# A change to a kernel

A Trainium2 kernel in raw Bass. Each change is traced through the code before it is run; then its result is given, and at the end why.

## The inputs

From the reference program:

~~~python
kernel_name = 'mk_flamingo_gated_d2_seqx_r8_975eb1'
~~~

The reference program's inputs, by name, type and shape:

~~~text
x: float32 [8, 128, 128]
ctx_1024: float32 [8, 128, 128]
g_xattn: float32 [2]
g_ffn: float32 [2]
L0_xattn_w_q: float32 [128, 128]
L0_xattn_b_q: float32 [128]
L0_xattn_w_k: float32 [128, 128]
L0_xattn_b_k: float32 [128]
L0_xattn_w_v: float32 [128, 128]
L0_xattn_b_v: float32 [128]
L0_xattn_w_o: float32 [128, 128]
L0_xattn_b_o: float32 [128]
L0_ffn_w_gate: float32 [512, 128]
L0_ffn_w_up: float32 [512, 128]
L0_ffn_w_down: float32 [128, 512]
L1_xattn_Wq: float32 [128, 128]
L1_xattn_bq: float32 [128]
L1_xattn_Wk: float32 [128, 128]
L1_xattn_bk: float32 [128]
L1_xattn_Wv: float32 [128, 128]
L1_xattn_bv: float32 [128]
L1_xattn_Wo: float32 [128, 128]
L1_xattn_bo: float32 [128]
L1_ffn_Wg: float32 [16, 128]
L1_ffn_We_gate: float32 [16, 64, 128]
L1_ffn_We_up: float32 [16, 64, 128]
L1_ffn_We_down: float32 [16, 128, 64]
L1_ffn_Ws_gate: float32 [256, 128]
L1_ffn_Ws_up: float32 [256, 128]
L1_ffn_Ws_down: float32 [128, 256]
L1_ffn_Wsg: float32 [1, 128]
~~~

## The kernel

This version passes the check below. Parts that the changes do not touch are left out, as marked.

~~~python
from contextlib import ExitStack
import numpy as np
import concourse.bass as bass
from concourse import mybir
F32 = mybir.dt.float32
BF16 = mybir.dt.bfloat16
ALU = mybir.AluOpType
ACT = mybir.ActivationFunctionType
AX = mybir.AxisListType
B, S, D = 8, 128, 128
H, DK = 16, 8
NG, NQ = 4, 4
QW = 32
VW = DK + 1
INNER = 512
KEYS = 8
HALF = 4
NE, HID, SHARED = 16, 64, 256
NR = NE + 1
NC = (NE * HID + SHARED) // 128
SCALE = float(DK) ** -0.5
EPS = 1e-5
QMIN = 1e-5
MAGIC = 1.5 * 2.0 ** 23
MASKED = -1e30
A_WQ, A_WK, A_WV, A_WO, A_ID = 0, 512, 1024, 1152, 1280
A_BQ, A_BK, A_BV, A_GX, A_GF = 1408, 1412, 1416, 1417, 1419
A_COLS = 1421
L_WQ, L_WK, L_WV, L_WO, L_MK, L_MV = (128 * k for k in range(6))
L_BQ, L_BK, L_BV = 768, 769, 770
L_COLS = 771
def build(nc, x, ctxT, aw, rows, fw, lw, sel, ew, out):
    es = ExitStack()
    with es:
        def sb(name, shape, dt=F32):
            return es.enter_context(nc.sbuf_tensor(name, shape, dt))
        def sem(name):
            return es.enter_context(nc.semaphore(name))
        bank = [es.enter_context(nc.psum_tensor(f"bank{i}", [128, 512], F32)) for i in range(8)]
        x_all = sb("x_all", [128, B * D])
        cT = sb("cT", [128, B * S])
        a = sb("a", [128, A_COLS])
        bo = sb("bo", [1, 2 * D])
        ones_row = sb("ones_row", [1, S])
        ones_sq = sb("ones_sq", [128, 128])
        maskb = sb("maskb", [128, 128], BF16)
        identb = sb("identb", [128, 128], BF16)
# ... lines 48 to 51 left out
        tg = sb("tg", [128, 4])
# ... lines 53 to 56 left out
        rstd = sb("rstd", [128, B])
        ident = a[:, A_ID:A_ID + 128]
        vaug = sb("vaug", [128, B * H * VW])
        xn = sb("xn", [128, 2, D])
        xnT = sb("xnT", [128, 2, S])
        kT = sb("kT", [128, 2, NG * S])
        qT = sb("qT", [128, 2, NG * S])
        mx = sb("mx", [128, 2, NQ, NG])
        sx = sb("sx", [128, NQ, NG * S])
        pr = sb("pr", [128, NQ, NG * S])
        pT = sb("pT", [128, 2, NG * S])
        rl = sb("rl", [128, H])
        on = sb("on", [128, D])
        oT = sb("oT", [128, S])
# ... lines 71 to 87 left out
        f_ht = sb("f_ht", [128, INNER])
        f_hq = sb("f_hq", [128, 2, INNER], BF16)
        f_hqT = sb("f_hqT", [128, 2, INNER], BF16)
        W = HALF * 128
        kb = sb("kb", [128, 2, W])
        vb = sb("vb", [128, 2, W])
        n3 = sb("n3", [128, 2, W])
        nT3 = sb("nT3", [128, 2, W])
        q3 = sb("q3", [128, 2, W])
        m3 = sb("m3", [128, 2, HALF * H])
        s3 = sb("s3", [128, 2, W])
        p3 = sb("p3", [128, 2, W])
        l3 = sb("l3", [128, 2, HALF * H])
        pT3 = sb("pT3", [128, 2, W])
        o3 = sb("o3", [128, 2, W])
        oT3 = sb("oT3", [128, 2, W])
        n4 = sb("n4", [128, 2, W])
        nT4 = sb("nT4", [128, 2, W])
        lg = sb("lg", [128, B, NR])
# ... lines 107 to 117 left out
        wr1 = sb("wr1", [128, B, NR])
        wr2 = sb("wr2", [128, B, NR])
        wT = sb("wT", [3 * NR, B * S], BF16)
        e_sil = sb("e_sil", [128, 2, W])
        e_t = sb("e_t", [128, 2, W])
        e_h = sb("e_h", [128, 2, W])
        names = """ld_x ld_c ld_a ld_r ld_f ld_l ld_s ld_e stored ident_ok const_ok gates_ok v_proj v_ok
            ln_stats ln_mv ln_ve ln_rstd
            a_xn a_xT a_xTs a_K a_ks a_Q a_qs a_S a_mx a_sub a_exp a_T a_Ts a_PV a_rl a_on a_OT a_OTs a_y a_res
            w_abs w_sum w_mean w_clip w_scale w_deq w_r32 w_clipd w_q
            f_xstep f_xqr f_xqTp f_xqTs f_gp f_up f_silr f_hr f_hstep f_htr f_hqr f_hTp f_hTs f_yp f_res
            k3p k3s v3p v3s n3r t3p t3s q3p q3s s3p m3r s3r p3r l3r r3r pt3p pt3s o3p o3r ot3p ot3s y3p x3r
            n4r t4p t4s lgp lgs r_top r_two r_rest r_chosen r_le r_ex r_exc r_den r_rden r_wt r_split wTp wTs
            e_Gp e_gp e_up e_silr e_tr e_hr e_yp e_res""".split()
        sm = {n: sem(n) for n in names}
        block = es.enter_context(nc.Block())
        def tok(t, n, w=128):
            return t[:, bass.ts(n, w)]
        STEPS1 = 6
        STEPS2 = 5
        @block.sync
        def _(sp):
            sp.dma_start(x_all[:, :], x).then_inc(sm["ld_x"], 16)
            sp.dma_start(a[:, :], aw).then_inc(sm["ld_a"], 16)
            sp.dma_start(fws[:, :], fw).then_inc(sm["ld_f"], 16)
            sp.dma_start(ews[:, :], ew).then_inc(sm["ld_e"], 16)
            for s in range(2):
                sp.wait_ge(sm["e_res"], s + 1)
                sp.dma_start(out[:, s * W:(s + 1) * W], x_all[:, s * W:(s + 1) * W]).then_inc(sm["stored"], 16)
            sp.wait_ge(sm["stored"], 32)
        @block.gpsimd
        def _(pool):
            nc.gpsimd.memset(identb[:, :], 0.0).then_inc(sm["ident_ok"], 1)
            nc.gpsimd.memset(maskb[:, :], 0.0).then_inc(sm["ident_ok"], 1)
            pool.wait_ge(sm["ident_ok"], 2)
            nc.gpsimd.affine_select(out=identb[:, :], in_=identb[:, :], compare_op=ALU.not_equal, fill=1.0,
                                    base=0, pattern=[[-1, 128]], channel_multiplier=1).then_inc(sm["ident_ok"], 1)
            nc.gpsimd.affine_select(out=maskb[:, :], in_=maskb[:, :], compare_op=ALU.is_ge, fill=MASKED,
                                    base=0, pattern=[[-1, 128]], channel_multiplier=1).then_inc(sm["ident_ok"], 1)
            nc.gpsimd.memset(ones_row[:, :], 1.0).then_inc(sm["const_ok"], 1)
            nc.gpsimd.memset(ones_sq[:, :], 1.0).then_inc(sm["const_ok"], 1)
            nc.gpsimd.memset(mhalf[:, :], -0.5).then_inc(sm["const_ok"], 1)
            nc.gpsimd.memset(top2[:, :, :], 3e38).then_inc(sm["const_ok"], 1)
            pool.wait_ge(sm["const_ok"], 4)
            def rstd_of(r):
                pool.wait_ge(sm["ln_mv"], 8 * (r + 1))
                nc.gpsimd.tensor_scalar(ve[:, :], mv[:, :].rearrange("p (b t) -> p b t", t=2)[:, :, 1], EPS, None,
                                        ALU.add).then_inc(sm["ln_ve"], 1)
                pool.wait_ge(sm["ln_ve"], r + 1)
                nc.gpsimd.tensor_tensor(rstd[:, :], ve[:, :], mhalf[:, :], ALU.pow).then_inc(sm["ln_rstd"], 1)
            rstd_of(0)
            pool.wait_ge(sm["w_scale"], 1)
            for m in range(3):
                nc.gpsimd.tensor_scalar(fq32[:, bass.ts(m, INNER)], fws[:, bass.ts(m, INNER)], fscale[:, m:m + 1],
                                        MAGIC, ALU.mult, ALU.add).then_inc(sm["w_r32"], 1)
            for m in range(3):
                pool.wait_ge(sm["w_r32"], m + 1)
                nc.gpsimd.tensor_scalar(fqc[:, bass.ts(m, INNER)], fq32[:, bass.ts(m, INNER)], MAGIC, 1.0,
                                        ALU.subtract, ALU.min).then_inc(sm["w_clipd"], 1)
            for m in range(3):
                pool.wait_ge(sm["w_clipd"], m + 1)
                nc.gpsimd.tensor_scalar(fq[:, m, :], fqc[:, bass.ts(m, INNER)], -1.0, None,
                                        ALU.max).then_inc(sm["w_q"], 1)
            rstd_of(1)
            rstd_of(2)
            rstd_of(3)
        @block.scalar
        def _(act):
            act.dma_start(cT[:, :], ctxT).then_inc(sm["ld_c"], 16)
            act.dma_start(bo[:, :], rows).then_inc(sm["ld_r"], 16)
            act.dma_start(lws[:, :], lw).then_inc(sm["ld_l"], 16)
            act.dma_start(sels[:, :], sel).then_inc(sm["ld_s"], 16)
            act.wait_ge(sm["ld_a"], 16)
            nc.scalar.activation(tg[:, :], a[:, A_GX:A_GX + 4], ACT.Tanh).then_inc(sm["gates_ok"], 1)
            def xT_copy(n, u):
                act.wait_ge(sm["a_xT"], n + 1)
                nc.scalar.activation(xnT[:, u, :], bank[6][:, 0:S], ACT.Copy).then_inc(sm["a_xTs"], 1)
            def oT_copy(n):
                act.wait_ge(sm["a_OT"], n + 1)
                nc.scalar.activation(oT[:, :], bank[7][:, 256:384], ACT.Identity,
                                     bias=a[:, A_BV:A_BV + 1]).then_inc(sm["a_OTs"], 1)
            def attn(n, first, last, un):
                def exp(j):
                    act.wait_ge(sm["a_sub"], 4 * n + j + 1)
                    if not first:
                        act.wait_ge(sm["a_T"], 4 * n + j - 3)
                    nc.scalar.activation(pr[:, j, :], sx[:, j, :], ACT.Exp, scale=SCALE).then_inc(sm["a_exp"], 1)
                def pT_copy(j):
                    act.wait_ge(sm["a_T"], 4 * n + j + 1)
                    if not first or j >= 2:
                        act.wait_ge(sm["a_PV"], 4 * n + j - 1)
                    nc.scalar.activation(pT[:, j % 2, :], bank[4 + j % 2][:, :], ACT.Copy).then_inc(sm["a_Ts"], 1)
                if not last:
                    xT_copy(n + 1, un)
                if not first:
                    oT_copy(n - 1)
                exp(0)
                exp(1)
                pT_copy(0)
                exp(2)
                pT_copy(1)
                exp(3)
                pT_copy(2)
                pT_copy(3)
            xT_copy(0, 0)
            attn(0, True, False, 1)
            with act.Fori(0, B // 2 - 1) as i:
                attn(2 * i + 1, False, False, 0)
                attn(2 * i + 2, False, False, 1)
            attn(B - 1, False, True, 0)
            oT_copy(B - 1)
            def xqT_copy(n, u):
                act.wait_ge(sm["f_xqTp"], n + 1)
                nc.scalar.activation(f_xqT[:, u, :], bank[0][:, :].bitcast(BF16)[:, 0:S], ACT.Copy).then_inc(sm["f_xqTs"], 1)
            def ffn(n, u, last):
                if not last:
                    xqT_copy(n + 1, 1 - u)
                act.wait_ge(sm["f_gp"], n + 1)
                act.wait_ge(sm["f_xstep"], STEPS1 * n + 4)
                nc.scalar.activation(f_sil[:, u, :], bank[1 + u][:, :], ACT.Silu,
                                     scale=f_deq[:, u, 0:1]).then_inc(sm["f_silr"], 1)
                act.wait_ge(sm["f_hstep"], STEPS2 * n + 4)
                nc.scalar.activation(f_ht[:, :], f_h[:, u, :], ACT.Identity,
                                     scale=f_ah[:, u, 2:3]).then_inc(sm["f_htr"], 1)
                act.wait_ge(sm["f_hTp"], n + 1)
                nc.scalar.activation(f_hqT[:, u, :], bank[5][:, :].bitcast(BF16)[:, 0:INNER], ACT.Copy).then_inc(sm["f_hTs"], 1)
# ... lines 244 to 284 left out
        def _(dve):
            V = nc.vector
            def aggregate(r):
                dve.wait_ge(sm["ln_stats"], B * (r + 1))
                for b in range(B):
                    V.bn_aggr(mv[:, 2 * b:2 * b + 2], stats[:, 6 * b:6 * b + 6]).then_inc(sm["ln_mv"], 1)
                dve.wait_ge(sm["ln_mv"], B * (r + 1))
                dve.wait_ge(sm["ln_rstd"], r + 1)
            def normalize(dst, n):
                return V.tensor_scalar(dst, tok(x_all, n), mv[:, bass.ds(2 * n, 1)], rstd[:, bass.ds(n, 1)],
                                       ALU.subtract, ALU.mult)
            dve.wait_ge(sm["ld_x"], 16)
            for b in range(B):
                V.bn_stats(stats[:, 6 * b:6 * b + 6], x_all[:, b * D:(b + 1) * D]).then_inc(sm["ln_stats"], 1)
            aggregate(0)
            normalize(xn[:, 0, :], 0).then_inc(sm["a_xn"], 1)
            va = vaug[:, :].rearrange("p (n e) -> p n e", e=VW)
            V.memset(va[:, :, DK:VW], 1.0).then_inc(sm["v_ok"], 1)
            for s in range(2):
                dve.wait_ge(sm["v_proj"], s + 1)
                V.tensor_copy(va[:, s * HALF * H:(s + 1) * HALF * H, 0:DK],
                              bank[4 + s][:, :].rearrange("p (n e) -> p n e", e=DK)).then_inc(sm["v_ok"], 1)
            def bias_bc(col):
                return a[:, col:col + NG].unsqueeze(2).to_broadcast([128, NG, S])
            def k_copy(n, u):
                dve.wait_ge(sm["a_K"], n + 1)
                V.tensor_tensor(kT[:, u, :].rearrange("p (g t) -> p g t", g=NG),
                                bank[6][:, :].rearrange("p (g t) -> p g t", g=NG), bias_bc(A_BK),
                                ALU.add).then_inc(sm["a_ks"], 1)
            def q_copy(n, u):
                dve.wait_ge(sm["a_Q"], n + 1)
                V.tensor_tensor(qT[:, u, :].rearrange("p (g t) -> p g t", g=NG),
                                bank[6][:, :].rearrange("p (g t) -> p g t", g=NG), bias_bc(A_BQ),
                                ALU.add).then_inc(sm["a_qs"], 1)
            def heads_out(n):
                o = bank[7][:, 0:H * VW].rearrange("p (h e) -> p h e", e=VW)
                dve.wait_ge(sm["a_PV"], 4 * n + 4)
                V.reciprocal(rl[:, :], o[:, :, DK]).then_inc(sm["a_rl"], 1)
                dve.wait_ge(sm["a_rl"], n + 1)
                V.tensor_tensor(on[:, :].rearrange("p (h e) -> p h e", e=DK), o[:, :, 0:DK],
                                rl[:, :].unsqueeze(2).to_broadcast([128, H, DK]), ALU.mult).then_inc(sm["a_on"], 1)
            def residual(n):
                dve.wait_ge(sm["a_y"], n + 1)
                V.scalar_tensor_tensor(tok(x_all, n), bank[7][:, 384:512], tg[:, 0:1], tok(x_all, n),
                                       ALU.mult, ALU.add).then_inc(sm["a_res"], 1)
                dve.wait_ge(sm["a_res"], n + 1)
                V.bn_stats(tok(stats, n, 6), tok(x_all, n)).then_inc(sm["ln_stats"], 1)
            def attn(n, u, first, last):
                def top(j):
                    dve.wait_ge(sm["a_S"], 4 * n + j + 1)
                    V.tensor_reduce(mx[:, u, j, :], bank[j][:, :].rearrange("p (g k) -> p g k", g=NG), AX.X,
                                    ALU.max).then_inc(sm["a_mx"], 1)
                def sub(j):
                    dve.wait_ge(sm["a_mx"], 4 * n + j + 1)
                    if not first:
                        dve.wait_ge(sm["a_exp"], 4 * n + j - 3)
                    V.tensor_tensor(sx[:, j, :].rearrange("p (g k) -> p g k", g=NG),
                                    bank[j][:, :].rearrange("p (g k) -> p g k", g=NG),
                                    mx[:, u, j, :].unsqueeze(2).to_broadcast([128, NG, S]),
                                    ALU.subtract).then_inc(sm["a_sub"], 1)
                if not last:
                    normalize(xn[:, 1 - u, :], n + 1).then_inc(sm["a_xn"], 1)
                if not first:
                    heads_out(n - 1)
                top(0)
                top(1)
                sub(0)
                if not last:
                    k_copy(n + 1, 1 - u)
                top(2)
                sub(1)
                if not first:
                    residual(n - 1)
                top(3)
                sub(2)
                sub(3)
                if not last:
                    q_copy(n + 1, 1 - u)
            dve.wait_ge(sm["ld_a"], 16)
            k_copy(0, 0)
            q_copy(0, 0)
            dve.wait_ge(sm["gates_ok"], 1)
            attn(0, 0, True, False)
            dve.wait_ge(sm["ld_f"], 16)
            V.tensor_reduce(fabs[:, :], fws[:, :].rearrange("p (m n) -> p m n", m=3), AX.X, ALU.add,
                            apply_absolute_value=True).then_inc(sm["w_abs"], 1)
# ... lines 371 to 377 left out
            V.tensor_scalar(fdeq[:, 2:3], fclip[:, 2:3], 1.0 / 127.0, tg[:, 2:3], ALU.mult, ALU.mult)\
                .then_inc(sm["w_deq"], 1)
            with dve.Fori(0, B // 2 - 1) as i:
                attn(2 * i + 1, 1, False, False)
                attn(2 * i + 2, 0, False, False)
            attn(B - 1, 1, False, True)
            heads_out(B - 1)
            dve.wait_ge(sm["ld_l"], 16)
            for s in range(2):
# ... lines 387 to 413 left out
            def ffn_residual(n, u):
                dve.wait_ge(sm["f_yp"], n + 1)
                V.scalar_tensor_tensor(tok(x_all, n), bank[6][:, 0:D], f_ah[:, u, 3:4], tok(x_all, n),
                                       ALU.mult, ALU.add).then_inc(sm["f_res"], 1)
                dve.wait_ge(sm["f_res"], n + 1)
                V.bn_stats(tok(stats, n, 6), tok(x_all, n)).then_inc(sm["ln_stats"], 1)
# ... lines 420 to 543 left out
        def _(pe):
            mm = nc.tensor.matmul
            pe.wait_ge(sm["ld_a"], 16)
            pe.wait_ge(sm["ld_c"], 16)
            pe.wait_ge(sm["const_ok"], 4)
            for s in range(2):
                for b in range(HALF):
                    last = mm(bank[4 + s][:, b * D:(b + 1) * D], cT[:, (HALF * s + b) * S:(HALF * s + b + 1) * S],
                              a[:, A_WV:A_WV + D], start=True, stop=True)
                last.then_inc(sm["v_proj"], 1)
            def xT(n, u):
                pe.wait_ge(sm["a_xn"], n + 1)
                nc.tensor.transpose(bank[6][:, 0:S], xn[:, u, :], ident).then_inc(sm["a_xT"], 1)
            def k_proj(n):
                pe.wait_ge(sm["a_xTs"], n + 1)
                for g in range(NG):
                    last = mm(bank[6][:, g * S:(g + 1) * S], a[:, A_WK + 128 * g:A_WK + 128 * (g + 1)], tok(cT, n),
                              start=True, stop=True)
                last.then_inc(sm["a_K"], 1)
            def q_proj(n, u):
                pe.wait_ge(sm["a_ks"], n + 1)
                for g in range(NG):
                    last = mm(bank[6][:, g * S:(g + 1) * S], a[:, A_WQ + 128 * g:A_WQ + 128 * (g + 1)], xnT[:, u, :],
                              start=True, stop=True)
                last.then_inc(sm["a_Q"], 1)
            def oT_heads(n):
                pe.wait_ge(sm["a_on"], n + 1)
                nc.tensor.transpose(bank[7][:, 256:384], on[:, :], ident).then_inc(sm["a_OT"], 1)
            def y_proj(n):
                pe.wait_ge(sm["a_OTs"], n + 1)
                mm(bank[7][:, 384:512], ones_row[:, :], bo[:, 0:D], start=True, stop=False)
                mm(bank[7][:, 384:512], oT[:, :], a[:, A_WO:A_WO + D], start=False, stop=True).then_inc(sm["a_y"], 1)
            def attn(n, u, first, last):
                pe.wait_ge(sm["a_qs"], n + 1)
                if not first:
                    pe.wait_ge(sm["a_sub"], 4 * n)
                for j in range(NQ):
                    mm(bank[j][:, :], identb[:, :], maskb[:, :].unsqueeze(1).to_broadcast([128, NG, S]),
                       start=True, stop=False)
                for g in range(NG):
                    for j in range(NQ):
                        rows = slice(QW * j, QW * (j + 1))
                        ins = mm(bank[j][:, g * S:(g + 1) * S], qT[rows, u, g * S:(g + 1) * S],
                                 kT[rows, u, g * S:(g + 1) * S], start=False, stop=(g == NG - 1))
                        if g == NG - 1:
                            ins.then_inc(sm["a_S"], 1)
                if not last:
                    xT(n + 1, 1 - u)
                if not first:
                    oT_heads(n - 1)
                if not last:
                    k_proj(n + 1)
                if not first:
                    y_proj(n - 1)
                def transposes(j):
                    pe.wait_ge(sm["a_exp"], 4 * n + j + 1)
                    if not first or j >= 2:
                        pe.wait_ge(sm["a_Ts"], 4 * n + j - 1)
                    for g in range(NG):
                        last = nc.tensor.transpose(bank[4 + j % 2][:, g * S:(g + 1) * S],
                                                   pr[:, j, g * S:(g + 1) * S], ident)
                    last.then_inc(sm["a_T"], 1)
                def pv(j):
                    pe.wait_ge(sm["a_Ts"], 4 * n + j + 1)
                    if j == 0 and not first:
                        pe.wait_ge(sm["a_res"], n)
                    for g in range(NG):
                        h = NQ * g + j
                        last = mm(bank[7][:, h * VW:(h + 1) * VW], pT[:, j % 2, g * S:(g + 1) * S],
                                  vaug[:, bass.ds(n * (H * VW) + h * VW, VW)], start=True, stop=True)
                    last.then_inc(sm["a_PV"], 1)
                transposes(0)
                transposes(1)
                pv(0)
                if not last:
                    q_proj(n + 1, 1 - u)
                transposes(2)
                pv(1)
                transposes(3)
                pv(2)
                pv(3)
            pe.wait_ge(sm["ident_ok"], 4)
            xT(0, 0)
            k_proj(0)
            q_proj(0, 0)
            pe.wait_ge(sm["v_ok"], 3)
            pe.wait_ge(sm["ld_r"], 16)
            attn(0, 0, True, False)
            pe.wait_ge(sm["a_qs"], 2)
            pe.wait_ge(sm["w_abs"], 1)
            mm(bank[6][:, 0:3], ones_sq[:, :], fabs[:, :], start=True, stop=True).then_inc(sm["w_sum"], 1)
            pe.wait_ge(sm["w_mean"], 1)
            with pe.Fori(0, B // 2 - 1) as i:
                attn(2 * i + 1, 1, False, False)
                attn(2 * i + 2, 0, False, False)
            attn(B - 1, 1, False, True)
            pe.wait_ge(sm["a_sub"], 4 * B)
            pe.wait_ge(sm["ld_l"], 16)
            for s in range(2):
# ... lines 643 to 651 left out
            def x_part(n, u, first):
                pe.wait_ge(sm["f_xqr"], n + 1)
                if not first:
                    pe.wait_ge(sm["f_xqTs"], n)
                nc.tensor.transpose(bank[0][:, :].bitcast(BF16)[:, 0:S], f_xq[:, u, :], identb[:, :]).then_inc(sm["f_xqTp"], 1)
            def gate_up(n, u, first):
                pe.wait_ge(sm["f_xqTs"], n + 1)
                if not first:
                    pe.wait_ge(sm["f_silr"], n - 1)
                    pe.wait_ge(sm["f_hr"], n - 1)
                mm(bank[1 + u][:, :], f_xqT[:, u, :], fq[:, 0, :], start=True, stop=True).then_inc(sm["f_gp"], 1)
                mm(bank[3 + u][:, :], f_xqT[:, u, :], fq[:, 1, :], start=True, stop=True).then_inc(sm["f_up"], 1)
# ... lines 664 to 692 left out
            hb = lambda s, b: slice((HALF * s + b) * S, (HALF * s + b + 1) * S)
            pe.wait_ge(sm["k3s"], 2)
            pe.wait_ge(sm["v3s"], 2)
            pe.wait_ge(sm["f_res"], B)
            for s in range(2):
                pe.wait_ge(sm["n3r"], s + 1)
                for b in range(HALF):
# ... lines 700 to 725 left out
                last.then_inc(sm["ot3p"], 1)
            for s in range(2):
                pe.wait_ge(sm["ot3s"], s + 1)
                mm(bank[6 + s][:, :], ones_row[:, :], bo[:, D:2 * D].unsqueeze(1).to_broadcast([1, HALF, D]),
                   start=True, stop=False)
                for b in range(HALF):
                    last = mm(bank[6 + s][:, b * D:(b + 1) * D], oT3[:, s, b * S:(b + 1) * S], lws[:, L_WO:L_WO + D],
# ... lines 733 to 766 left out
            def expert(c):
                return [ews[:, (3 * c + m) * 128:(3 * c + m + 1) * 128] for m in range(3)]
# ... lines 769 to 781 left out
def kernel(**inputs):
    import concourse.bacc as bacc
    import ml_dtypes
    from concourse.bass_utils import run_bass_kernel_spmd
    i = {k: np.asarray(v) for k, v in inputs.items()}
    f32 = np.float32
    def heads_padded(w):
        t = w.T.reshape(D, NG, NQ, DK)
        return np.pad(t, ((0, 0), (0, 0), (0, 0), (0, QW - DK))).reshape(D, NG * 128)
    def bias_padded(b):
        t = np.pad(b.reshape(NG, NQ, DK), ((0, 0), (0, 0), (0, QW - DK)))
        return t.reshape(NG, 128).T
    def all_rows(v):
        return np.broadcast_to(v.reshape(1, -1), (128, v.size))
    def chunks(w):
        return w.reshape(-1, 128, D).transpose(2, 0, 1)
    def down_chunks(w):
        return w.T.reshape(-1, 128, D).transpose(1, 0, 2)
    x = i["x"].transpose(1, 0, 2).reshape(S, B * D)
    ctxT = i["ctx_1024"].transpose(2, 0, 1).reshape(D, B * S)
    aw = np.concatenate([
        heads_padded(i["L0_xattn_w_q"]), heads_padded(i["L0_xattn_w_k"]), i["L0_xattn_w_v"].T, i["L0_xattn_w_o"].T,
        np.eye(128, dtype=f32), bias_padded(i["L0_xattn_b_q"]), bias_padded(i["L0_xattn_b_k"]),
        i["L0_xattn_b_v"].reshape(D, 1), all_rows(i["g_xattn"]), all_rows(i["g_ffn"])], axis=1)
    rows = np.concatenate([i["L0_xattn_b_o"], i["L1_xattn_bo"]]).reshape(1, 2 * D)
    fw = np.concatenate([i["L0_ffn_w_gate"].T, i["L0_ffn_w_up"].T,
                         down_chunks(i["L0_ffn_w_down"]).reshape(128, INNER)], axis=1)
    sees = (np.arange(S)[:, None] % H == np.arange(D)[None, :] // DK).astype(f32)
# ... lines 810 to 813 left out
    sel = np.tile((np.arange(NR)[:, None] == owner[None, :]), (3, 1)).astype(ml_dtypes.bfloat16)
# ... lines 815 to 823 left out
    args = {k[3:]: nc.dram_tensor(k, v.shape, mybir.dt.from_np(v.dtype), kind="ExternalInput").ap()
            for k, v in arrays.items()}
    out = nc.dram_tensor("out_x", (S, B * D), F32, kind="ExternalOutput").ap()
# ... lines 827 to 830 left out
~~~

## The check

Each version is built for the chip and then run in the instruction-level simulator with its race detector on. The run must end, and the outputs must be finite and agree with the reference within bounds. A version can fail by a data race, a semaphore race, a deadlock, NaN or inf, wrong values, a read of memory that it has not written, or a refusal by the build. The simulator fills memory that was never written with NaN and refuses most reads of bytes that still belong to an earlier tile.

## Change 1, to the kernel above

~~~diff
--- before.py
+++ after.py
@@ -9,8 +9,10 @@
 AX = mybir.AxisListType
 B, S, D = 8, 128, 128
 H, DK = 16, 8
-NG, NQ = 4, 4
-QW = 32
+NG, NJ = 8, 2
+Q_PART = (0, 0, 1, 0, 2, 1, 1, 2)
+K_PART = (0, 1, 0, 2, 0, 1, 2, 1)
+NB = 4
 VW = DK + 1
 INNER = 512
 KEYS = 8
@@ -23,9 +25,9 @@
 QMIN = 1e-5
 MAGIC = 1.5 * 2.0 ** 23
 MASKED = -1e30
-A_WQ, A_WK, A_WV, A_WO, A_ID = 0, 512, 1024, 1152, 1280
-A_BQ, A_BK, A_BV, A_GX, A_GF = 1408, 1412, 1416, 1417, 1419
-A_COLS = 1421
+A_WQ, A_WK, A_WV, A_WO, A_ID, A_BO = (128 * k for k in range(6))
+A_BQ, A_BK, A_BV, A_GX, A_GF = 768, 769, 770, 771, 773
+A_COLS = 775
 L_WQ, L_WK, L_WV, L_WO, L_MK, L_MV = (128 * k for k in range(6))
 L_BQ, L_BK, L_BV = 768, 769, 770
 L_COLS = 771
@@ -40,7 +42,7 @@
         x_all = sb("x_all", [128, B * D])
         cT = sb("cT", [128, B * S])
         a = sb("a", [128, A_COLS])
-        bo = sb("bo", [1, 2 * D])
+        bo = sb("bo", [1, D])
         ones_row = sb("ones_row", [1, S])
         ones_sq = sb("ones_sq", [128, 128])
         maskb = sb("maskb", [128, 128], BF16)
@@ -57,14 +59,19 @@
         rstd = sb("rstd", [128, B])
         ident = a[:, A_ID:A_ID + 128]
         vaug = sb("vaug", [128, B * H * VW])
-        xn = sb("xn", [128, 2, D])
-        xnT = sb("xnT", [128, 2, S])
-        kT = sb("kT", [128, 2, NG * S])
-        qT = sb("qT", [128, 2, NG * S])
-        mx = sb("mx", [128, 2, NQ, NG])
-        sx = sb("sx", [128, NQ, NG * S])
-        pr = sb("pr", [128, NQ, NG * S])
-        pT = sb("pT", [128, 2, NG * S])
+        W = HALF * 128
+        xn = sb("xn", [128, 2, W])
+        xnT = sb("xnT", [128, 2, W])
+        full = sb("full", [128, 4, W])
+        rest1 = sb("rest1", [128, 4, W])
+        parts = sb("parts", [128, 4, 3, W], BF16)
+        qx = sb("qx", [128, NG, B * S], BF16)
+        kx = sb("kx", [128, NG, NJ, B * S], BF16)
+        mx = sb("mx", [128, 2, NB, 4])
+        sx = sb("sx", [128, NB, W])
+        pr = sb("pr", [128, NB, W])
+        pT = sb("pT", [128, 2, W])
+        gbo = sb("gbo", [128, D])
         rl = sb("rl", [128, H])
         on = sb("on", [128, D])
         oT = sb("oT", [128, S])
@@ -88,19 +95,14 @@
         f_ht = sb("f_ht", [128, INNER])
         f_hq = sb("f_hq", [128, 2, INNER], BF16)
         f_hqT = sb("f_hqT", [128, 2, INNER], BF16)
-        W = HALF * 128
         kb = sb("kb", [128, 2, W])
         vb = sb("vb", [128, 2, W])
-        n3 = sb("n3", [128, 2, W])
-        nT3 = sb("nT3", [128, 2, W])
-        q3 = sb("q3", [128, 2, W])
+        n3, nT3 = full[:, 0:2, :], full[:, 2:4, :]
+        q3, s3 = rest1[:, 0:2, :], rest1[:, 2:4, :]
+        p3, pT3 = sx[:, 0:2, :], sx[:, 2:4, :]
+        o3, oT3 = pr[:, 0:2, :], pr[:, 2:4, :]
         m3 = sb("m3", [128, 2, HALF * H])
-        s3 = sb("s3", [128, 2, W])
-        p3 = sb("p3", [128, 2, W])
         l3 = sb("l3", [128, 2, HALF * H])
-        pT3 = sb("pT3", [128, 2, W])
-        o3 = sb("o3", [128, 2, W])
-        oT3 = sb("oT3", [128, 2, W])
         n4 = sb("n4", [128, 2, W])
         nT4 = sb("nT4", [128, 2, W])
         lg = sb("lg", [128, B, NR])
@@ -118,12 +120,13 @@
         wr1 = sb("wr1", [128, B, NR])
         wr2 = sb("wr2", [128, B, NR])
         wT = sb("wT", [3 * NR, B * S], BF16)
-        e_sil = sb("e_sil", [128, 2, W])
-        e_t = sb("e_t", [128, 2, W])
-        e_h = sb("e_h", [128, 2, W])
+        e_sil = full[:, 0:2, :]
+        e_t = full[:, 2:4, :]
+        e_h = rest1[:, 0:2, :]
         names = """ld_x ld_c ld_a ld_r ld_f ld_l ld_s ld_e stored ident_ok const_ok gates_ok v_proj v_ok
             ln_stats ln_mv ln_ve ln_rstd
-            a_xn a_xT a_xTs a_K a_ks a_Q a_qs a_S a_mx a_sub a_exp a_T a_Ts a_PV a_rl a_on a_OT a_OTs a_y a_res
+            a_xn a_xT a_xTs p_proj p_full p_hi p_r1 p_mid p_lo kx_zero packed_q0 packed_q1 packed_k0 packed_k1
+            gbo_ok x_bo a_S a_mx a_sub a_exp a_T a_Ts a_PV a_rl a_on a_OT a_OTs a_y a_res
             w_abs w_sum w_mean w_clip w_scale w_deq w_r32 w_clipd w_q
             f_xstep f_xqr f_xqTp f_xqTs f_gp f_up f_silr f_hr f_hstep f_htr f_hqr f_hTp f_hTs f_yp f_res
             k3p k3s v3p v3s n3r t3p t3s q3p q3s s3p m3r s3r p3r l3r r3r pt3p pt3s o3p o3r ot3p ot3s y3p x3r
@@ -137,8 +140,19 @@
         STEPS2 = 5
         @block.sync
         def _(sp):
+            sp.dma_start(a[:, :], aw).then_inc(sm["ld_a"], 16)
             sp.dma_start(x_all[:, :], x).then_inc(sm["ld_x"], 16)
-            sp.dma_start(a[:, :], aw).then_inc(sm["ld_a"], 16)
+            for s in range(2):
+                sp.wait_ge(sm["p_lo"], 2 * s + 1)
+                sp.wait_ge(sm["kx_zero"], 2)
+                for r in range(8):
+                    for j in range(NJ):
+                        sp.dma_start(kx[16 * r + 8 * j:16 * r + 8 * j + 8, :, j, s * W:(s + 1) * W],
+                                     parts[64 * j:64 * j + 64, 2 * s, K_PART[r], :]).then_inc(sm[f"packed_k{s}"], 16)
+                sp.wait_ge(sm["p_lo"], 2 * s + 2)
+                for r in range(8):
+                    sp.dma_start(qx[16 * r:16 * r + 16, :, s * W:(s + 1) * W],
+                                 parts[:, 2 * s + 1, Q_PART[r], :]).then_inc(sm[f"packed_q{s}"], 16)
             sp.dma_start(fws[:, :], fw).then_inc(sm["ld_f"], 16)
             sp.dma_start(ews[:, :], ew).then_inc(sm["ld_e"], 16)
             for s in range(2):
@@ -165,7 +179,13 @@
                                         ALU.add).then_inc(sm["ln_ve"], 1)
                 pool.wait_ge(sm["ln_ve"], r + 1)
                 nc.gpsimd.tensor_tensor(rstd[:, :], ve[:, :], mhalf[:, :], ALU.pow).then_inc(sm["ln_rstd"], 1)
+            nc.gpsimd.memset(kx[:, :, :, W:2 * W].bitcast(F32), 0.0).then_inc(sm["kx_zero"], 1)
             rstd_of(0)
+            pool.wait_ge(sm["gbo_ok"], 1)
+            pool.wait_ge(sm["a_xn"], 2)
+            nc.gpsimd.tensor_tensor(x_all[:, :].rearrange("p (b d) -> p b d", d=D),
+                                    x_all[:, :].rearrange("p (b d) -> p b d", d=D),
+                                    gbo[:, :].unsqueeze(1).to_broadcast([128, B, D]), ALU.add).then_inc(sm["x_bo"], 1)
             pool.wait_ge(sm["w_scale"], 1)
             for m in range(3):
                 nc.gpsimd.tensor_scalar(fq32[:, bass.ts(m, INNER)], fws[:, bass.ts(m, INNER)], fscale[:, m:m + 1],
@@ -189,14 +209,27 @@
             act.dma_start(sels[:, :], sel).then_inc(sm["ld_s"], 16)
             act.wait_ge(sm["ld_a"], 16)
             nc.scalar.activation(tg[:, :], a[:, A_GX:A_GX + 4], ACT.Tanh).then_inc(sm["gates_ok"], 1)
-            def xT_copy(n, u):
-                act.wait_ge(sm["a_xT"], n + 1)
-                nc.scalar.activation(xnT[:, u, :], bank[6][:, 0:S], ACT.Copy).then_inc(sm["a_xTs"], 1)
+            act.wait_ge(sm["gates_ok"], 1)
+            nc.scalar.activation(gbo[:, :], a[:, A_BO:A_BO + D], ACT.Copy, scale=tg[:, 0:1]).then_inc(sm["gbo_ok"], 1)
+            def project_copy(m):
+                bias = a[:, A_BQ:A_BQ + 1] if m % 2 else a[:, A_BK:A_BK + 1]
+                act.wait_ge(sm["p_proj"], m + 1)
+                nc.scalar.activation(parts[:, m, 0, :], bank[m][:, :], ACT.Identity, bias=bias).then_inc(sm["p_hi"], 1)
+                nc.scalar.activation(full[:, m, :], bank[m][:, :], ACT.Identity, bias=bias).then_inc(sm["p_full"], 1)
+            def xT_copy(s):
+                act.wait_ge(sm["a_xT"], s + 1)
+                nc.scalar.activation(xnT[:, s, :], bank[6 + s][:, :], ACT.Copy).then_inc(sm["a_xTs"], 1)
+            project_copy(0)
+            xT_copy(0)
+            project_copy(1)
+            project_copy(2)
+            xT_copy(1)
+            project_copy(3)
             def oT_copy(n):
                 act.wait_ge(sm["a_OT"], n + 1)
-                nc.scalar.activation(oT[:, :], bank[7][:, 256:384], ACT.Identity,
+                nc.scalar.activation(oT[:, :], bank[6][:, 0:S], ACT.Identity,
                                      bias=a[:, A_BV:A_BV + 1]).then_inc(sm["a_OTs"], 1)
-            def attn(n, first, last, un):
+            def attn(n, first):
                 def exp(j):
                     act.wait_ge(sm["a_sub"], 4 * n + j + 1)
                     if not first:
@@ -207,8 +240,6 @@
                     if not first or j >= 2:
                         act.wait_ge(sm["a_PV"], 4 * n + j - 1)
                     nc.scalar.activation(pT[:, j % 2, :], bank[4 + j % 2][:, :], ACT.Copy).then_inc(sm["a_Ts"], 1)
-                if not last:
-                    xT_copy(n + 1, un)
                 if not first:
                     oT_copy(n - 1)
                 exp(0)
@@ -219,12 +250,9 @@
                 exp(3)
                 pT_copy(2)
                 pT_copy(3)
-            xT_copy(0, 0)
-            attn(0, True, False, 1)
-            with act.Fori(0, B // 2 - 1) as i:
-                attn(2 * i + 1, False, False, 0)
-                attn(2 * i + 2, False, False, 1)
-            attn(B - 1, False, True, 0)
+            attn(0, True)
+            with act.Fori(1, B) as n:
+                attn(n, False)
             oT_copy(B - 1)
             def xqT_copy(n, u):
                 act.wait_ge(sm["f_xqTp"], n + 1)
@@ -293,29 +321,31 @@
             def normalize(dst, n):
                 return V.tensor_scalar(dst, tok(x_all, n), mv[:, bass.ds(2 * n, 1)], rstd[:, bass.ds(n, 1)],
                                        ALU.subtract, ALU.mult)
+            V.memset(kx[:, :, :, 0:W].bitcast(F32), 0.0).then_inc(sm["kx_zero"], 1)
             dve.wait_ge(sm["ld_x"], 16)
             for b in range(B):
                 V.bn_stats(stats[:, 6 * b:6 * b + 6], x_all[:, b * D:(b + 1) * D]).then_inc(sm["ln_stats"], 1)
             aggregate(0)
-            normalize(xn[:, 0, :], 0).then_inc(sm["a_xn"], 1)
+            for s in range(2):
+                for b in range(HALF):
+                    last = normalize(xn[:, s, b * D:(b + 1) * D], HALF * s + b)
+                last.then_inc(sm["a_xn"], 1)
+            def split(m):
+                dve.wait_ge(sm["p_full"], m + 1)
+                V.tensor_tensor(rest1[:, m, :], full[:, m, :], parts[:, m, 0, :], ALU.subtract).then_inc(sm["p_r1"], 1)
+                dve.wait_ge(sm["p_r1"], m + 1)
+                V.tensor_copy(parts[:, m, 1, :], rest1[:, m, :]).then_inc(sm["p_mid"], 1)
+                dve.wait_ge(sm["p_mid"], m + 1)
+                V.tensor_tensor(parts[:, m, 2, :], rest1[:, m, :], parts[:, m, 1, :],
+                                ALU.subtract).then_inc(sm["p_lo"], 1)
             va = vaug[:, :].rearrange("p (n e) -> p n e", e=VW)
             V.memset(va[:, :, DK:VW], 1.0).then_inc(sm["v_ok"], 1)
             for s in range(2):
                 dve.wait_ge(sm["v_proj"], s + 1)
                 V.tensor_copy(va[:, s * HALF * H:(s + 1) * HALF * H, 0:DK],
                               bank[4 + s][:, :].rearrange("p (n e) -> p n e", e=DK)).then_inc(sm["v_ok"], 1)
-            def bias_bc(col):
-                return a[:, col:col + NG].unsqueeze(2).to_broadcast([128, NG, S])
-            def k_copy(n, u):
-                dve.wait_ge(sm["a_K"], n + 1)
-                V.tensor_tensor(kT[:, u, :].rearrange("p (g t) -> p g t", g=NG),
-                                bank[6][:, :].rearrange("p (g t) -> p g t", g=NG), bias_bc(A_BK),
-                                ALU.add).then_inc(sm["a_ks"], 1)
-            def q_copy(n, u):
-                dve.wait_ge(sm["a_Q"], n + 1)
-                V.tensor_tensor(qT[:, u, :].rearrange("p (g t) -> p g t", g=NG),
-                                bank[6][:, :].rearrange("p (g t) -> p g t", g=NG), bias_bc(A_BQ),
-                                ALU.add).then_inc(sm["a_qs"], 1)
+            for m in range(4):
+                split(m)
             def heads_out(n):
                 o = bank[7][:, 0:H * VW].rearrange("p (h e) -> p h e", e=VW)
                 dve.wait_ge(sm["a_PV"], 4 * n + 4)
@@ -325,46 +355,37 @@
                                 rl[:, :].unsqueeze(2).to_broadcast([128, H, DK]), ALU.mult).then_inc(sm["a_on"], 1)
             def residual(n):
                 dve.wait_ge(sm["a_y"], n + 1)
-                V.scalar_tensor_tensor(tok(x_all, n), bank[7][:, 384:512], tg[:, 0:1], tok(x_all, n),
+                V.scalar_tensor_tensor(tok(x_all, n), bank[6][:, S:2 * S], tg[:, 0:1], tok(x_all, n),
                                        ALU.mult, ALU.add).then_inc(sm["a_res"], 1)
                 dve.wait_ge(sm["a_res"], n + 1)
                 V.bn_stats(tok(stats, n, 6), tok(x_all, n)).then_inc(sm["ln_stats"], 1)
-            def attn(n, u, first, last):
+            def attn(n, u, first):
                 def top(j):
                     dve.wait_ge(sm["a_S"], 4 * n + j + 1)
-                    V.tensor_reduce(mx[:, u, j, :], bank[j][:, :].rearrange("p (g k) -> p g k", g=NG), AX.X,
+                    V.tensor_reduce(mx[:, u, j, :], bank[j][:, :].rearrange("p (h k) -> p h k", h=4), AX.X,
                                     ALU.max).then_inc(sm["a_mx"], 1)
                 def sub(j):
                     dve.wait_ge(sm["a_mx"], 4 * n + j + 1)
                     if not first:
                         dve.wait_ge(sm["a_exp"], 4 * n + j - 3)
-                    V.tensor_tensor(sx[:, j, :].rearrange("p (g k) -> p g k", g=NG),
-                                    bank[j][:, :].rearrange("p (g k) -> p g k", g=NG),
-                                    mx[:, u, j, :].unsqueeze(2).to_broadcast([128, NG, S]),
+                    V.tensor_tensor(sx[:, j, :].rearrange("p (h k) -> p h k", h=4),
+                                    bank[j][:, :].rearrange("p (h k) -> p h k", h=4),
+                                    mx[:, u, j, :].unsqueeze(2).to_broadcast([128, 4, S]),
                                     ALU.subtract).then_inc(sm["a_sub"], 1)
-                if not last:
-                    normalize(xn[:, 1 - u, :], n + 1).then_inc(sm["a_xn"], 1)
-                if not first:
-                    heads_out(n - 1)
                 top(0)
                 top(1)
                 sub(0)
-                if not last:
-                    k_copy(n + 1, 1 - u)
+                if not first:
+                    heads_out(n - 1)
+                sub(1)
                 top(2)
-                sub(1)
-                if not first:
-                    residual(n - 1)
                 top(3)
                 sub(2)
                 sub(3)
-                if not last:
-                    q_copy(n + 1, 1 - u)
-            dve.wait_ge(sm["ld_a"], 16)
-            k_copy(0, 0)
-            q_copy(0, 0)
-            dve.wait_ge(sm["gates_ok"], 1)
-            attn(0, 0, True, False)
+                if not first:
+                    residual(n - 1)
+            dve.wait_ge(sm["x_bo"], 1)
+            attn(0, 0, True)
             dve.wait_ge(sm["ld_f"], 16)
             V.tensor_reduce(fabs[:, :], fws[:, :].rearrange("p (m n) -> p m n", m=3), AX.X, ALU.add,
                             apply_absolute_value=True).then_inc(sm["w_abs"], 1)
@@ -378,9 +399,9 @@
             V.tensor_scalar(fdeq[:, 2:3], fclip[:, 2:3], 1.0 / 127.0, tg[:, 2:3], ALU.mult, ALU.mult)\
                 .then_inc(sm["w_deq"], 1)
             with dve.Fori(0, B // 2 - 1) as i:
-                attn(2 * i + 1, 1, False, False)
-                attn(2 * i + 2, 0, False, False)
-            attn(B - 1, 1, False, True)
+                attn(2 * i + 1, 1, False)
+                attn(2 * i + 2, 0, False)
+            attn(B - 1, 1, False)
             heads_out(B - 1)
             dve.wait_ge(sm["ld_l"], 16)
             for s in range(2):
@@ -546,97 +567,85 @@
             pe.wait_ge(sm["ld_a"], 16)
             pe.wait_ge(sm["ld_c"], 16)
             pe.wait_ge(sm["const_ok"], 4)
+            def q_proj(s):
+                pe.wait_ge(sm["a_xn"], s + 1)
+                for b in range(HALF):
+                    last = nc.tensor.transpose(bank[6 + s][:, b * S:(b + 1) * S], xn[:, s, b * D:(b + 1) * D], ident)
+                last.then_inc(sm["a_xT"], 1)
+                pe.wait_ge(sm["a_xTs"], s + 1)
+                mm(bank[2 * s + 1][:, :], a[:, A_WQ:A_WQ + D], xnT[:, s, :], start=True, stop=True)\
+                    .then_inc(sm["p_proj"], 1)
+            def k_proj(s):
+                mm(bank[2 * s][:, :], a[:, A_WK:A_WK + D], cT[:, s * W:(s + 1) * W], start=True, stop=True)\
+                    .then_inc(sm["p_proj"], 1)
+            k_proj(0)
+            q_proj(0)
+            k_proj(1)
+            q_proj(1)
             for s in range(2):
                 for b in range(HALF):
                     last = mm(bank[4 + s][:, b * D:(b + 1) * D], cT[:, (HALF * s + b) * S:(HALF * s + b + 1) * S],
                               a[:, A_WV:A_WV + D], start=True, stop=True)
                 last.then_inc(sm["v_proj"], 1)
-            def xT(n, u):
-                pe.wait_ge(sm["a_xn"], n + 1)
-                nc.tensor.transpose(bank[6][:, 0:S], xn[:, u, :], ident).then_inc(sm["a_xT"], 1)
-            def k_proj(n):
-                pe.wait_ge(sm["a_xTs"], n + 1)
-                for g in range(NG):
-                    last = mm(bank[6][:, g * S:(g + 1) * S], a[:, A_WK + 128 * g:A_WK + 128 * (g + 1)], tok(cT, n),
-                              start=True, stop=True)
-                last.then_inc(sm["a_K"], 1)
-            def q_proj(n, u):
-                pe.wait_ge(sm["a_ks"], n + 1)
-                for g in range(NG):
-                    last = mm(bank[6][:, g * S:(g + 1) * S], a[:, A_WQ + 128 * g:A_WQ + 128 * (g + 1)], xnT[:, u, :],
-                              start=True, stop=True)
-                last.then_inc(sm["a_Q"], 1)
             def oT_heads(n):
                 pe.wait_ge(sm["a_on"], n + 1)
-                nc.tensor.transpose(bank[7][:, 256:384], on[:, :], ident).then_inc(sm["a_OT"], 1)
+                nc.tensor.transpose(bank[6][:, 0:S], on[:, :], ident).then_inc(sm["a_OT"], 1)
             def y_proj(n):
                 pe.wait_ge(sm["a_OTs"], n + 1)
-                mm(bank[7][:, 384:512], ones_row[:, :], bo[:, 0:D], start=True, stop=False)
-                mm(bank[7][:, 384:512], oT[:, :], a[:, A_WO:A_WO + D], start=False, stop=True).then_inc(sm["a_y"], 1)
-            def attn(n, u, first, last):
-                pe.wait_ge(sm["a_qs"], n + 1)
-                if not first:
-                    pe.wait_ge(sm["a_sub"], 4 * n)
-                for j in range(NQ):
-                    mm(bank[j][:, :], identb[:, :], maskb[:, :].unsqueeze(1).to_broadcast([128, NG, S]),
+                mm(bank[6][:, S:2 * S], oT[:, :], a[:, A_WO:A_WO + D], start=True, stop=True).then_inc(sm["a_y"], 1)
+            def attn(n, first):
+                for j in range(NB):
+                    if not first:
+                        pe.wait_ge(sm["a_sub"], 4 * n + j - 3)
+                    mm(bank[j][:, :], identb[:, :], maskb[:, :].unsqueeze(1).to_broadcast([128, 4, S]),
                        start=True, stop=False)
-                for g in range(NG):
-                    for j in range(NQ):
-                        rows = slice(QW * j, QW * (j + 1))
-                        ins = mm(bank[j][:, g * S:(g + 1) * S], qT[rows, u, g * S:(g + 1) * S],
-                                 kT[rows, u, g * S:(g + 1) * S], start=False, stop=(g == NG - 1))
-                        if g == NG - 1:
-                            ins.then_inc(sm["a_S"], 1)
-                if not last:
-                    xT(n + 1, 1 - u)
-                if not first:
-                    oT_heads(n - 1)
-                if not last:
-                    k_proj(n + 1)
-                if not first:
-                    y_proj(n - 1)
+                    for t in range(2):
+                        last = mm(bank[j][:, t * 2 * S:(t + 1) * 2 * S], qx[:, 2 * j + t, bass.ts(n, S)],
+                                  kx[:, 2 * j + t, :, bass.ts(n, S)], start=False, stop=(t == 1))
+                    last.then_inc(sm["a_S"], 1)
                 def transposes(j):
                     pe.wait_ge(sm["a_exp"], 4 * n + j + 1)
                     if not first or j >= 2:
                         pe.wait_ge(sm["a_Ts"], 4 * n + j - 1)
-                    for g in range(NG):
+                    for g in range(4):
                         last = nc.tensor.transpose(bank[4 + j % 2][:, g * S:(g + 1) * S],
                                                    pr[:, j, g * S:(g + 1) * S], ident)
                     last.then_inc(sm["a_T"], 1)
                 def pv(j):
                     pe.wait_ge(sm["a_Ts"], 4 * n + j + 1)
                     if j == 0 and not first:
-                        pe.wait_ge(sm["a_res"], n)
-                    for g in range(NG):
-                        h = NQ * g + j
+                        pe.wait_ge(sm["a_on"], n)
+                    for g in range(4):
+                        h = 4 * j + g
                         last = mm(bank[7][:, h * VW:(h + 1) * VW], pT[:, j % 2, g * S:(g + 1) * S],
                                   vaug[:, bass.ds(n * (H * VW) + h * VW, VW)], start=True, stop=True)
                     last.then_inc(sm["a_PV"], 1)
                 transposes(0)
+                if not first:
+                    oT_heads(n - 1)
                 transposes(1)
                 pv(0)
-                if not last:
-                    q_proj(n + 1, 1 - u)
+                if not first:
+                    y_proj(n - 1)
                 transposes(2)
                 pv(1)
                 transposes(3)
                 pv(2)
                 pv(3)
             pe.wait_ge(sm["ident_ok"], 4)
-            xT(0, 0)
-            k_proj(0)
-            q_proj(0, 0)
             pe.wait_ge(sm["v_ok"], 3)
-            pe.wait_ge(sm["ld_r"], 16)
-            attn(0, 0, True, False)
-            pe.wait_ge(sm["a_qs"], 2)
+            pe.wait_ge(sm["packed_k0"], 16 * 16)
+            pe.wait_ge(sm["packed_q0"], 16 * 8)
+            attn(0, True)
             pe.wait_ge(sm["w_abs"], 1)
             mm(bank[6][:, 0:3], ones_sq[:, :], fabs[:, :], start=True, stop=True).then_inc(sm["w_sum"], 1)
             pe.wait_ge(sm["w_mean"], 1)
-            with pe.Fori(0, B // 2 - 1) as i:
-                attn(2 * i + 1, 1, False, False)
-                attn(2 * i + 2, 0, False, False)
-            attn(B - 1, 1, False, True)
+            with pe.Fori(1, HALF) as n:
+                attn(n, False)
+            pe.wait_ge(sm["packed_k1"], 16 * 16)
+            pe.wait_ge(sm["packed_q1"], 16 * 8)
+            with pe.Fori(HALF, B) as n:
+                attn(n, False)
             pe.wait_ge(sm["a_sub"], 4 * B)
             pe.wait_ge(sm["ld_l"], 16)
             for s in range(2):
@@ -726,7 +735,7 @@
                 last.then_inc(sm["ot3p"], 1)
             for s in range(2):
                 pe.wait_ge(sm["ot3s"], s + 1)
-                mm(bank[6 + s][:, :], ones_row[:, :], bo[:, D:2 * D].unsqueeze(1).to_broadcast([1, HALF, D]),
+                mm(bank[6 + s][:, :], ones_row[:, :], bo[:, :].unsqueeze(1).to_broadcast([1, HALF, D]),
                    start=True, stop=False)
                 for b in range(HALF):
                     last = mm(bank[6 + s][:, b * D:(b + 1) * D], oT3[:, s, b * S:(b + 1) * S], lws[:, L_WO:L_WO + D],
@@ -785,12 +794,8 @@
     from concourse.bass_utils import run_bass_kernel_spmd
     i = {k: np.asarray(v) for k, v in inputs.items()}
     f32 = np.float32
-    def heads_padded(w):
-        t = w.T.reshape(D, NG, NQ, DK)
-        return np.pad(t, ((0, 0), (0, 0), (0, 0), (0, QW - DK))).reshape(D, NG * 128)
-    def bias_padded(b):
-        t = np.pad(b.reshape(NG, NQ, DK), ((0, 0), (0, 0), (0, QW - DK)))
-        return t.reshape(NG, 128).T
+    def jdg(w):
+        return w.reshape(NG, NJ, DK, -1).transpose(1, 2, 0, 3).reshape(D, -1)
     def all_rows(v):
         return np.broadcast_to(v.reshape(1, -1), (128, v.size))
     def chunks(w):
@@ -800,10 +805,10 @@
     x = i["x"].transpose(1, 0, 2).reshape(S, B * D)
     ctxT = i["ctx_1024"].transpose(2, 0, 1).reshape(D, B * S)
     aw = np.concatenate([
-        heads_padded(i["L0_xattn_w_q"]), heads_padded(i["L0_xattn_w_k"]), i["L0_xattn_w_v"].T, i["L0_xattn_w_o"].T,
-        np.eye(128, dtype=f32), bias_padded(i["L0_xattn_b_q"]), bias_padded(i["L0_xattn_b_k"]),
+        jdg(i["L0_xattn_w_q"]).T, jdg(i["L0_xattn_w_k"]).T, i["L0_xattn_w_v"].T, i["L0_xattn_w_o"].T,
+        np.eye(128, dtype=f32), all_rows(i["L0_xattn_b_o"]), jdg(i["L0_xattn_b_q"]), jdg(i["L0_xattn_b_k"]),
         i["L0_xattn_b_v"].reshape(D, 1), all_rows(i["g_xattn"]), all_rows(i["g_ffn"])], axis=1)
-    rows = np.concatenate([i["L0_xattn_b_o"], i["L1_xattn_bo"]]).reshape(1, 2 * D)
+    rows = i["L1_xattn_bo"].reshape(1, D)
     fw = np.concatenate([i["L0_ffn_w_gate"].T, i["L0_ffn_w_up"].T,
                          down_chunks(i["L0_ffn_w_down"]).reshape(128, INNER)], axis=1)
     sees = (np.arange(S)[:, None] % H == np.arange(D)[None, :] // DK).astype(f32)
~~~

### Trace

1. The hunks, in order.
- Constants: NG=8, NJ=2, NB=4, part tables, new `a` columns (A_COLS 775), `bo` of [1,128].
- Buffers: new `full`, `rest1`, `parts`, `qx`, `kx`, `gbo`; wider `xn`, `xnT`; `n3`…`oT3` and `e_*` become views of `full`, `rest1`, `sx`, `pr`.
- Names: adds p_*, kx_zero, packed_*, gbo_ok, x_bo; drops a_K, a_ks, a_Q, a_qs.
- Sync: 16 k DMAs and 8 q DMAs per half.
- Pool: zeroes half of `kx`, adds `gbo` into `x_all`.
- Scalar: project copies of banks 0-3, `oT_copy` from bank 6, attention loop over 1..7.
- Vector: `kx` zero, eight normalizes, `split`, reordered `attn`.
- Tensor: projections first, packed score matmuls, bank 6 for oT and y, reordered `attn`.
- Host: `jdg` layout, `rows` shortened.

2. Columns of `aw`. The six 128-wide blocks end at 768. Biases sit at 768, 769 and 770, gates at 771-772 and 773-774. That totals 775. `tg` reads 771:775, all written by ld_a.

3. Packing. `jdg` puts head 2g+j, element d, at partition 64j+8d+g. For k, the source [64,512] walks d, g, t, and destination `kx[16r+8j : +8, :, j, ...]` walks the same 8·8·512 elements. For q, 128·512 equals 16·8·512. Dim 0 alone carries partitions on both sides, as the Trainium skill's DMA engine page requires. Whether the builder takes the unequal shapes is not printed. The eight part pairs are hh, hm, mh, hl, lh, mm, ml, lm, which drops only ll.

4. Score columns. Bank j, half t uses group 2j+t with two 128-key blocks, so the column block is head 4j+2t+jj. `pv` takes `h = 4 * j + g`. The head order matches. The zeros of `kx` remove the other head's rows. Both memsets raise kx_zero, and Sync waits for 2, the whole total. Each output is 256 columns, and two fill 512, one bank.

5. Totals of packed semaphores. Per half, k gets 16 DMAs × 16 = 256 and q gets 8 × 16 = 128. PE waits `16 * 16` and `16 * 8`, the full totals, so no partial engine counts can satisfy them.

6. Startup order. PE: k_proj(0) to bank 0, q_proj(0) through bank 6 to bank 1, k_proj(1) to bank 2, q_proj(1) through bank 7 to bank 3. ACT: project_copy(0), xT_copy(0), project_copy(1), project_copy(2), xT_copy(1), project_copy(3). p_proj reaches 1, 2, 3, 4 in step, and a_xT 1, 2. No ACT wait here needs a later ACT act, so startup moves on. DVE reaches both normalizes after ln_rstd 1, which Pool gives after its memset.

7. Does PE's first mask write wait for ACT's reads of banks 0-3? Banks 0 and 1: packed_q0 follows p_lo 2, which follows p_full 2. Bank 2: project_copy(2) stands before xT_copy(1) on ACT, and q_proj(1) waits a_xTs 2. Bank 3: project_copy(3) is ACT's last read. The waits before `attn(0, True)` are ident_ok, v_ok 3, packed_k0 and packed_q0; none follows p_full 4. In attn(0), `if not first` skips the a_sub wait, so the bank 3 write has no printed order after that read. In time, 24 DMAs lie between q_proj's early half and attn(0), so an actual overlap is unlikely, yet the order is missing. This stays open as a possible race.

8. `x_all` bias. Pool waits gbo_ok 1 and a_xn 2, so all eight normalizes have read `x_all` first. DVE waits x_bo 1 before attn(0), hence before any residual. The algebra is x + tg·bo + tg·y, as before.

9. Attention n=0. PE raises a_S 1..4. DVE runs top(0), top(1), sub(0), sub(1), top(2), top(3), sub(2), sub(3), giving a_sub 4. ACT runs exp(0), exp(1), pT_copy(0), and so on, with no oT_copy, since first is true. PE transposes and pv complete: a_exp 4, a_T 4, a_Ts 4, a_PV 4. This trip ends.

10. Between n=0 and n=1, PE waits w_abs 1 and w_mean 1. DVE gives w_abs after ld_f, which Sync issues once p_lo 4 has been met. The mean lines are partly left out. The removed a_qs wait guarded bank 6 against q_copy, which is gone; the last reader of bank 6 was xT_copy(0), and PE has waited a_xTs.

11. Attention n=1, does PE still supply a_OT before ACT needs it? ACT order, from the kept lines: `if not first: oT_copy(n - 1)`, then `exp(0)`. oT_copy(0) executes `act.wait_ge(sm["a_OT"], n + 1)` with n=0, so it needs a_OT ≥ 1.
PE order in the new body: four score banks, then `transposes(0)`, and only then `oT_heads(n - 1)`. transposes(0) executes `pe.wait_ge(sm["a_exp"], 4 * n + j + 1)`, that is a_exp ≥ 5.
a_exp stands at 4 after n=0, and its fifth increment is ACT's exp(0) of n=1, which sits behind oT_copy(0). a_OT stands at 0, and its first increment is PE's oT_heads(0), which sits behind transposes(0).

12. Can anything else break that circle? a_OT is raised only in oT_heads, a_exp only in attention's exp. A sequencer does not pass a blocked wait in its own stream. DVE can progress: sub(0) raises a_sub 5, heads_out(0) sees a_PV 4 and raises a_on 1, and residual(0) then waits on a_y 1, which PE never reaches. The prior body issued oT_heads before transposes(0), which served ACT in time; the move alone closes the cycle. It is independent of timing.

13. Remaining places. Bank 6 reuse: oT_heads(n-1) waits a_on n, which DVE gives after residual(n-2), so columns S:2S are read before reuse. Bank 7 at pv(0) waits a_on n, which covers both reads of heads_out. `n3`, `q3` and the other views lie behind the attention loop and partly in unseen lines. The space total cannot be formed from the printed buffers; known growth is near 28 KiB.

14. Weighing. Bank 3's missing order in step 7 comes earlier but depends on how strictly unordered accesses are reported, and its two accesses are far apart in time. The ACT/PE cycle at n=1 holds on every schedule. The forecast is a run that stops with ACT on a_OT ≥ 1 and PE on a_exp ≥ 5, with a race report on bank 3 as the lesser alternative.

Verdict before the run: it deadlocks (chance of passing: 3 in 100).

### Result

The version failed with a data race.

~~~text
PsumBankConflict: PSUM bank conflict (core 0): PE WRITE(bank3) and the earlier Activation READ(bank3) both use PSUM bank 3, partitions 0-31, and nothing orders them: the earlier instruction is Activation instruction #16 and engine PE is only synchronized with Activation instructions through #14.
Prior Instruction I-192 : ACT Activation out=[dt.float32@full_set+1536:[[2048, 128], [1, 512]]] in=[dt.float32@bank3_set:[[512, 128], [1, 512]], dt.float32@a_set+768:[[775, 128], [1, 1]], 1, 0] func=ActivationFunctionType.Identity  update:S[p_full]++1
Current Instruction I-1233 :  PE Matmult out=[dt.float32@bank3_set:[[512, 128], [1, 512]]] in=[dt.bfloat16@maskb_set:[[128, 128], [0, 4], [1, 128]], dt.bfloat16@identb_set:[[128, 128], [1, 128]]] start_tensor_calc=True stop_tensor_calc=False tile_size=(128, 128) tile_position=(0, 0) 
~~~

## Trying a fix

Step 7 found it: Activation #16 is `project_copy(3)`'s `p_full` read of bank3; PE, ordered only through #14, writes the mask there. PE needs `p_full` 4. Also mended: step 11's ACT/PE cycle, and the dropped `ld_r` wait that guarded `bo`.

~~~diff
--- before.py
+++ after.py
@@ -241,7 +241,7 @@
                         act.wait_ge(sm["a_PV"], 4 * n + j - 1)
                     nc.scalar.activation(pT[:, j % 2, :], bank[4 + j % 2][:, :], ACT.Copy).then_inc(sm["a_Ts"], 1)
+                exp(0)
                 if not first:
                     oT_copy(n - 1)
-                exp(0)
                 exp(1)
                 pT_copy(0)
@@ -637,4 +637,6 @@
             pe.wait_ge(sm["packed_k0"], 16 * 16)
             pe.wait_ge(sm["packed_q0"], 16 * 8)
+            pe.wait_ge(sm["p_full"], 4)
+            pe.wait_ge(sm["ld_r"], 16)
             attn(0, True)
             pe.wait_ge(sm["w_abs"], 1)
~~~

`p_full` 4 comes after both ACT reads of bank 3, and nothing before it on ACT needs `attn(0, True)`. With `exp(0)` first, `transposes(0)` can run, then `oT_heads`, then `oT_copy`, so the cycle at n=1 is gone; `y_proj` still follows `a_OTs`. The `ld_r` wait orders the load of `bo` before its only printed read. The remaining risk lies in left-out lines that may rely on old bank or buffer uses, or in the reused views. Chance of passing: 84 in 100.

The patched version passed the check.

The patched version passed, so no reported fault remains; it was not run on a chip. The patch cures the missing order. `p_full` 4 stands ahead of all four banks though only bank 3 lacks cover, which gives up possible overlap of the earlier banks' score work with `project_copy(3)`; a wait at bank 3's mask would do. `ld_r` could wait nearer to `bo[:, :]`. No run tested a hunk alone.

## Why change 1 failed

The rule is that two engines' accesses to one PSUM bank and quadrant need an order; the Trainium skill's PSUM page says that the chip neither arbitrates nor stalls there. Before the change ACT did not read banks 0-3 ahead of attention, so the peeled iteration needed no wait.

Chip harm is unclear (not run). `p_proj` 4, all that `project_copy(3)` lacks from PE, precedes the `v_proj` matmuls, and `split` and the half's 24 DMAs come later still. Overlap is improbable, but no semaphore forbids it.

The trace in hindsight. Step 14 went wrong. Step 7 had found the exact pair, yet step 14 set it below the cycle because "its two accesses are far apart in time". It assumed without checking that distance in time matters to a detector that judges by semaphore order. The bank 3 write comes in `attn(0, True)`, ahead of n=1 in PE's program, so the race is met first.

Steps 11 and 12 hold by the code: ACT waits on `a_OT` 1 ahead of `exp(0)`, and PE waits on `a_exp` 5 ahead of `oT_heads`. The failing run stopped before that point.

No step listed the removed `pe.wait_ge(sm["ld_r"], 16)`. Among the printed lines no wait on `ld_r` then stands before PE's `bo[:, :]` matmul. No run shows that fault.

To carry over. When a change gives an engine new accesses to PSUM banks that another engine uses later, a peeled first iteration included, list each bank's last access by each other engine and the semaphore that covers it. Rank a missing order by where it stands in the program, since a race detector does not excuse a long gap in time.
